# A change to a kernel

A Trainium2 kernel in raw Bass. Each change is traced through the code before it is run; then its result is given, and at the end why.

## The inputs

From the reference program:

~~~python
kernel_name = 'mk_prb_d2_jaxref_r8_9daaf6'
~~~

The reference program's inputs, by name, type and shape:

~~~text
L0_attn_encodings: float32 [8, 512, 128]
L0_attn_attn_w: float32 [384, 128]
L0_attn_attn_b: float32 [384]
L0_attn_out_w: float32 [128, 128]
L0_attn_out_b: float32 [128]
L0_ffn_w_fc: float32 [512, 128]
L0_ffn_b_fc: float32 [512]
L0_ffn_w_proj: float32 [128, 512]
L0_ffn_b_proj: float32 [128]
L1_attn_Wq: float32 [128, 128]
L1_attn_Wkv: float32 [256, 128]
L1_attn_Wo: float32 [128, 128]
L1_ffn_Wg: float32 [8, 128, 512]
L1_ffn_Wu: float32 [8, 128, 512]
L1_ffn_Wd: float32 [8, 512, 128]
~~~

## The kernel

This version passes the check below. Parts that the changes do not touch are left out, as marked.

~~~python
from contextlib import ExitStack
import numpy as np
import concourse.bass as bass
from concourse import mybir
F32 = mybir.dt.float32
F32R = mybir.dt.float32r
BF16 = mybir.dt.bfloat16
U32 = mybir.dt.uint32
ALU = mybir.AluOpType
ACT = mybir.ActivationFunctionType
AX = mybir.AxisListType
B, N, D = 8, 512, 128
HEADS, HD = 16, 8
P = 128
NT = N // P
PAIRS = HEADS // 2
STEPS = PAIRS * B
FFN = 512
NC = FFN // P
EXPERTS = 8
QBLK = 32
PARTS = 3
STACK = PARTS * PARTS * HD
MSTACK = 2 * 2 * HD
AHEAD = 3
K_SLOTS = (1, 0, 1, 2, 0, 1)
WHOLE_SLOT, SHALLOW_SLOT = 1, 0
MROW, MROWS = 96, 4
NEG = -1.0e30
LN_EPS = 1e-5
DEN_EPS = 1e-8
MAGIC = 1.5 * 2.0 ** 20
TINY = 2.0 ** -126
PAIR_ROWS = 2 * HD
HEADS_OF_PAIR = 2
VW = 32
PV_COLS = 2 * NT * HD
START = 2
UNITS = [[(0, 0, 0)], [(1, 0, 0)], [(0, 1, 0), (0, 3, 384)], [(1, 1, 0), (1, 3, 384)], [(0, 2, 0), (1, 2, 256)]]
NU = len(UNITS)
def width(kb):
    return N - P * kb
def credit(eng, sems):
    for sem in sems:
        eng.sem_inc(sem, START)
def wait(eng, sem, count):
    eng.wait_ge(sem, count + START)
def hold(eng, sem, count):
    wait(eng, sem, count)
    eng.nop(nofuse=True)
def windows(ap, n):
    return bass.AP(tensor=ap.tensor, offset=ap.offset, ap=[[PAIR_ROWS * N, n], [N, n * PAIR_ROWS], [1, N]])
def heads_of(attn, b, t):
    return attn[:, 2 * PV_COLS:].rearrange("p (u b t c) -> p u b t c", u=PAIRS, b=B, t=NT)[:, :, b, t, :]
class Steps:
    def __init__(self, eng, sem, base=0):
        self.eng, self.sem, self.base, self.n = eng, sem, base, 0
    def inc(self, ins):
        self.n += 1
        return ins.then_inc(self.sem, 1)
    def ready(self):
        hold(self.eng, self.sem, self.base + self.n)
def build(nc, x, wq0, wk0, wv0, bq0, bk0, bv0, wo0, bo0, w_fc, b_fc, w_proj, b_proj,
          wq1, wk1, wv1, wo1, wg, wu, wd, out):
    q_d = nc.dram_tensor("q_parts_d", [STEPS + AHEAD, PARTS, PAIR_ROWS, N], BF16, kind="Internal").ap()
    k_d = nc.dram_tensor("k_parts_d", [STEPS + AHEAD, len(K_SLOTS), PAIR_ROWS, N], BF16, kind="Internal").ap()
    v_d = nc.dram_tensor("v_d", [STEPS, P, PV_COLS], F32, kind="Internal").ap()
    x1_d = nc.dram_tensor("x1_d", [B, P, NT * D], F32, kind="Internal").ap()
    fb_d = nc.dram_tensor("fc_bias_parts_d", [PARTS, FFN], BF16, kind="Internal").ap()
    with ExitStack() as keep:
        def sb(name, shape, dt, stack=keep):
            return stack.enter_context(nc.sbuf_tensor(name, shape, dt))
        ident = sb("ident", [P, P], F32)
        identb = sb("identb", [P, P], BF16)
        attn = sb("attn", [P, (STEPS + 2) * PV_COLS], F32)
        banks = [keep.enter_context(nc.psum_tensor(f"bank{i}", [P, N], F32)) for i in range(8)]
        xT = sb("xT_hi", [P, B * N], F32R), sb("xT_lo", [P, B * N], F32R)
        with ExitStack() as early:
            xs = sb("xs", [P, B * N], F32, early)
            project(nc, 0, xs, xT, ident, identb, attn, banks, q_d, k_d, v_d, x1_d, fb_d,
                    (wq0, wk0, wv0, bq0, bk0, bv0), None, (x, w_fc, b_fc, w_proj, b_proj, bo0))
            attend(nc, 0, xT, None, None, identb, ident, attn, banks, q_d, k_d, v_d)
            project(nc, 1, xs, xT, ident, identb, attn, banks, q_d, k_d, v_d, x1_d, fb_d,
                    (wq1, wk1, wv1, None, None, None), wo0, None)
        acc = sb("acc", [P, B * N], F32)
        attend(nc, 1, xT, acc, (wg, wu, wd), identb, ident, attn, banks, q_d, k_d, v_d)
        finish(nc, acc, ident, attn, banks, x1_d, wo1, out)
def project(nc, layer, xs, xT, ident, identb, attn, banks, q_d, k_d, v_d, x1_d, fb_d, w, wo_in, ffn):
    wq_in, wk_in, wv_in, bq_in, bk_in, bv_in = w
    scale = float(HD) ** -0.5
    first = layer == 0
    with ExitStack() as ctx:
        L = f"p{layer}_"
        def sb(name, shape, dt=F32):
            return ctx.enter_context(nc.sbuf_tensor(L + name, shape, dt))
        def sem(name):
            return ctx.enter_context(nc.semaphore(L + name))
# ... lines 98 to 114 left out
        dve_step, pool_step = sem("dve_step"), sem("pool_step")
        T_bank, Q_bank, K_bank, V_bank = banks[0:4]
        if first:
            x_dram, wfc_in, bfc_in, wpj_in, bpj_in, bo_in = ffn
# ... lines 119 to 135 left out
            h_ready, gelu_ready, y_ready, y_added = sem("h_ready"), sem("gelu_ready"), sem("y_ready"), sem("y_added")
            H_banks, QT_bank, Y_bank = banks[4:6], banks[6], banks[7]
            QT = QT_bank[:, 0:N // 2].bitcast(BF16)
            NQ = 1 + NT
            WQ = 2
        else:
            wo = sb("wo", [P, D])
            at, atT = sb("at", [P, NT, D]), sb("atT", [P, N])
            at_ready, atr_ready, atT_ready, ao_ready = sem("at_ready"), sem("atr_ready"), sem("atT_ready"), sem("ao_ready")
            x1_ready, x1_out = sem("x1_ready"), sem("x1_out")
            hi_x_ready, lo_x_ready = sem("hi_x_ready"), sem("lo_x_ready")
            AT_bank, AO_bank = banks[4:6]
        STORES = 16 * (PARTS + len(K_SLOTS))
        n_weights = (3 + 3 + 2 + 1 + 2) if first else 4
# ... lines 150 to 209 left out
                def shift(src, n, buf):
                    wait(pool, magic_ready, n + 1)
                    nc.gpsimd.tensor_tensor(
                        shifted[:, buf, :].rearrange("p (g k) -> p g k", k=QBLK), src,
                        magic[:, buf, :].unsqueeze(2).to_broadcast([P, 16, QBLK]), ALU.add).then_inc(shifted_ready, 1)
# ... lines 215 to 243 left out
        def _(dve):
            def magic_of(src, n, buf, steps):
                nc.vector.tensor_reduce(amax[:, buf, :], src, AX.X, ALU.max, apply_absolute_value=True).then_inc(dve_step, 1)
                steps.n += 1
                steps.ready()
                steps.inc(nc.vector.tensor_scalar(amax[:, buf, :].bitcast(U32), amax[:, buf, :].bitcast(U32), 0x7F800000, None,
                                                  ALU.bitwise_and))
                steps.ready()
                nc.vector.tensor_scalar(magic[:, buf, :], amax[:, buf, :], TINY, MAGIC, ALU.max, ALU.mult).then_inc(magic_ready, 1)
            def unshift(n, buf, turned):
                wait(dve, shifted_ready, n + 1)
                wait(dve, qT_ready, turned)
                nc.vector.tensor_tensor(
                    quant[:, buf, :].rearrange("p (g k) -> p g k", k=QBLK),
                    shifted[:, buf, :].rearrange("p (g k) -> p g k", k=QBLK),
                    magic[:, buf, :].unsqueeze(2).to_broadcast([P, 16, QBLK]), ALU.subtract).then_inc(quant_ready, 1)
# ... lines 260 to 282 left out
            def body(b):
# ... lines 284 to 298 left out
                st.ready()
                nc.vector.tensor_scalar(veps[:, :], mv[:, :, 1], LN_EPS, None, ALU.add).then_inc(var_ready, 1)
                wait(dve, rstd_ready, b + 1)
                wait(dve, tr_ready, b)
# ... lines 303 to 316 left out
                wait(dve, qkv_ready, 3 * b + 2)
                nc.vector.tensor_scalar(qk32[:, 1, :], K_bank[:, :], bk[:, :], None, ALU.add).then_inc(qk32_ready, 1)
                wait(dve, qkv_ready, 3 * b + 3)
                wait(dve, v_out, 16 * b)
# ... lines 321 to 333 left out
            DVE_STEPS = 2 * NT + 2 * (1 + NT) if first else 2 * NT
# ... lines 335 to 338 left out
        def _(act):
# ... lines 340 to 343 left out
            with act.Fori(0, B) as b:
# ... lines 345 to 367 left out
                else:
                    def hT(t):
                        wait(act, qT_ready, WQ + NQ * b + 2 + t)
                        nc.scalar.activation(hqT[:, t % 2, :, :].rearrange("p c n -> p (c n)"), QT, ACT.Copy).then_inc(qT_copied, 1)
                    for t in range(NT):
                        buf = (t + 1) % 2
                        wait(act, h_ready, NT * b + t + 1)
                        wait(act, shifted_ready, WQ + NQ * b + (t if t >= 2 else t - 1))
                        nc.scalar.activation(gelu[:, buf, :], H_banks[t % 2][:, :], ACT.Gelu).then_inc(gelu_ready, 1)
                        if t == 1:
# ... lines 378 to 384 left out
        def _(pe):
            def turn(n, buf):
                wait(pe, quant_ready, n + 1)
                wait(pe, qT_copied, n)
                for c in range(NC):
                    ins = nc.tensor.transpose(QT[:, bass.ts(c, P)], quant[:, buf, bass.ts(c, P)], identb[:, :])
                ins.then_inc(qT_ready, 1)
# ... lines 392 to 399 left out
            with pe.Fori(0, B) as b:
                if not first:
                    wait(pe, at_ready, b + 1)
                    for t in range(NT):
# ... lines 404 to 406 left out
                    for t in range(NT):
                        ins = nc.tensor.matmul(AO_bank[:, bass.ts(t, D)], atT[:, bass.ts(t, P)], wo[:, :], start=True, stop=True)
                    ins.then_inc(ao_ready, 1)
                wait(pe, xn_ready, b + 1)
                wait(pe, xnT_ready, b)
                if not first:
                    wait(pe, hi_x_ready, b)
                for t in range(NT):
# ... lines 415 to 417 left out
                wait(pe, qk32_ready, 2 * b)
                nc.tensor.matmul(Q_bank[:, :], wq[:, :], xnT[:, :], start=True, stop=True).then_inc(qkv_ready, 1)
                nc.tensor.matmul(K_bank[:, :], wk[:, :], xnT[:, :], start=True, stop=True).then_inc(qkv_ready, 1)
                wait(pe, v_ready, b)
                for t in range(NT):
                    ins = nc.tensor.matmul(V_bank[:, bass.ts(t, D)], xnT[:, bass.ts(t, P)], wv[:, :], start=True, stop=True)
                ins.then_inc(qkv_ready, 1)
                if first:
# ... lines 426 to 428 left out
                    def fc(t):
                        wait(pe, gelu_ready, NT * b + t - 1 if t else NT * b)
                        nc.tensor.matmul(H_banks[t % 2][:, :], xqT[:, bass.ts(t, P)], wfc[:, :], start=True, stop=False)
                        nc.tensor.matmul(H_banks[t % 2][:, :], onesb[:, :], bfc[:, :], start=False, stop=True).then_inc(h_ready, 1)
                    def proj(t):
                        wait(pe, qT_copied, WQ + NQ * b + 2 + t)
                        y = Y_bank[:, bass.ts(t, D)]
                        nc.tensor.matmul(y, ones[0:2, :], out_bias[:, :], start=True, stop=False)
                        for c in range(NC):
                            ins = nc.tensor.matmul(y, hqT[:, t % 2, c, :], wpj[:, c, :], start=False, stop=c == NC - 1)
                        if t == NT - 1:
                            ins.then_inc(y_ready, 1)
# ... lines 441 to 447 left out
def attend(nc, layer, xT, acc, experts, identb, ident, attn, banks, q_d, k_d, v_d):
    moe = experts is not None
    with ExitStack() as ctx:
        L = f"a{layer}_"
        def sb(name, shape, dt=F32):
            return ctx.enter_context(nc.sbuf_tensor(L + name, shape, dt))
        def sem(name):
            return ctx.enter_context(nc.semaphore(L + name))
        qs, ks = sb("qs", [P, 2, 2, N], BF16), sb("ks", [P, 2, 2, N], BF16)
        qm, km = sb("qm", [P, 2, 2, N], BF16), sb("km", [P, 2, 2, N], BF16)
        E = sb("E", [P, 2, NU, N])
        vin, V = sb("vin", [P, 2, NT, 2, HD]), sb("V", [P, 2, NT, 2, VW])
        mask = sb("mask", [P, N], BF16)
        mx = sb("mx", [P, 2, NT, 2])
        nm = sb("nm", [P, NT, 2, 2], BF16)
        O = sb("O", [P, N])
# ... lines 464 to 466 left out
        v_in = sem("v_in")
        S_ready, S_used, T_ready, exp_done = sem("S_ready"), sem("S_used"), sem("T_ready"), sem("exp_done")
        nm_ready, mT_ready, mrow_ready = sem("nm_ready"), sem("mT_ready"), sem("mrow_ready")
        masked, V_ready, pv_done, O_copied = sem("masked"), sem("V_ready"), sem("pv_done"), sem("O_copied")
        oT_ready, oT_used = sem("oT_ready"), sem("oT_used")
        T_banks, pv_bank = banks[2:4], banks[4]
        MASKS = 3
        if moe:
# ... lines 475 to 477 left out
            RH = 4
# ... lines 479 to 483 left out
            h_hi_ready, h_lo_ready, acc_ready, acc_added = (sem(n) for n in ("h_hi_ready", "h_lo_ready", "acc_ready", "acc_added"))
            g_bank, u_bank, d_bank = banks[5:8]
            UG = 2 * NC
            LAG = 3
        SETUP = 7 + 2 * HEADS_OF_PAIR
        ZEROS = 2 * RH + 3 if moe else 0
        def all_steps(eng, step):
            if not moe:
                with eng.Fori(0, STEPS // 2) as f:
                    for k in range(2):
                        step(f, k, None, 0, None)
                return
            with eng.Fori(0, EXPERTS // 2) as u:
                for s in range(2):
                    for k in range(2):
                        step(u * B + s * (B // 2), k, k, s, u)
                    with eng.Fori(1, B // 2) as c:
                        for k in range(2):
                            step(u * B + s * (B // 2) + c, k, 2 * c + k, s, u)
        def S_bank(s, j):
            return banks[(7 * s + 2 + j) % 2 if moe else (NU * s + j) % 2]
        def O_bank(s):
            return banks[7 * s % 2] if moe else banks[5]
        def M_bank(s):
            bank = banks[(7 * s + 1) % 2] if moe else banks[6]
            return bank[MROW:MROW + MROWS, 0:N // 2].bitcast(BF16)
        block = ctx.enter_context(nc.Block())
        @block.sync
        def _(sp):
            def load_k(dst, buf, i, n, slot, done):
                sp.dma_start(dst[0:n * n * HD, buf, :, :], windows(k_d[i, slot:slot + n + 1], n)).then_inc(done[buf], 16)
            def load_q(dst, buf, i, n, done):
                src = q_d[i, 0:n, :, :].rearrange("(o a) r t -> o (a r) t", o=1).to_broadcast([n, n * PAIR_ROWS, N])
                sp.dma_start(dst[0:n * n * HD, buf, :, :], src).then_inc(done[buf], 16)
            def load_whole(buf, i):
                load_q(qs, buf, i, PARTS, whole_in)
                load_k(ks, buf, i, PARTS, WHOLE_SLOT, whole_in)
            def load_shallow(buf, i):
                load_q(qm, buf, i, 2, shallow_in)
                load_k(km, buf, i, 2, SHALLOW_SLOT, shallow_in)
            def load_expert(x):
                sp.dma_start(wst[:, 0, :], wg_in[x]).then_inc(w_in, 16)
                sp.dma_start(wst[:, 1, :], wu_in[x]).then_inc(w_in, 16)
                sp.dma_start(wst[:, 2, :].rearrange("p (c n) -> p c n", c=NC), wd_in[x].rearrange("(c p) n -> p c n", p=P)).then_inc(w_in, 16)
# ... lines 528 to 532 left out
            if moe:
                load_expert(0)
            wait(sp, S_ready, NU)
            load_shallow(0, 2)
            if moe:
                wait(sp, w_lo_ready, 3)
                load_expert(1)
            def step(f, k, b, s, u):
                i, o = 2 * f + k, 1 - k
                if k == 0:
                    hold(sp, V_ready, i)
                    sp.dma_start(vin[:, :, :, :, :].rearrange("p k t h d -> p k (t h d)"),
                                 v_d[bass.ds(i, 2)].rearrange("k p c -> p k c")).then_inc(v_in, 16)
                hold(sp, T_ready, NU * i)
                load_whole(o, i + 1)
                hold(sp, S_ready, NU * (i + 2))
                load_shallow(o, i + 3)
                if moe and isinstance(b, int) and b == 1:
                    hold(sp, w_lo_ready, 3 * (2 * u + s + 2))
                    load_expert((u + 1) % (EXPERTS // 2) * 2 + s)
            all_steps(sp, step)
            for buf, n in ((0, STEPS // 2 + 2), (1, STEPS // 2 + 1)):
                wait(sp, shallow_in[buf], 32 * n)
            wait(sp, whole_in[0], 32 * (STEPS // 2 + 1))
            if moe:
                sp.wait_ge(w_in, 48 * (EXPERTS + 2))
        @block.gpsimd
        def _(pool):
            credit(pool, [V_ready, masked] + ([h_lo_ready, w_lo_ready] if moe else []))
            nc.gpsimd.memset(qm[:, :, :, :], 0.0).then_inc(setup, 1)
            nc.gpsimd.memset(km[:, :, :, :], 0.0).then_inc(setup, 1)
            nc.gpsimd.memset(qs[:, :, :, :], 0.0).then_inc(setup, 1)
            nc.gpsimd.memset(ks[:, :, :, :], 1.0).then_inc(setup, 1)
            nc.gpsimd.memset(mask[:, :], 0.0).then_inc(setup, 1)
            nc.gpsimd.memset(E[:, 1, :, :], 1.0).then_inc(setup, 1)
            pool.wait_ge(setup, 6)
            nc.gpsimd.affine_select(out=mask[:, N - P:N], in_=mask[:, N - P:N], compare_op=ALU.is_ge, fill=NEG,
                                    base=0, pattern=[[-1, P]], channel_multiplier=1).then_inc(setup, 1)
            for head in range(HEADS_OF_PAIR):
# ... lines 572 to 589 left out
            def keep_causal(part, blocks):
                nc.gpsimd.affine_select(out=part, in_=part, compare_op=ALU.is_ge, fill=0.0, base=0,
                                        pattern=[[0, blocks], [1, P]], channel_multiplier=-1).then_inc(masked, 1)
            def lo(f, n):
                hold(pool, h_hi_ready, UG * f + n + 1)
                nc.gpsimd.tensor_tensor(h_lo[:, n % RH, :], h[:, n % RH, :], h_hi[:, n % RH, :].bitcast(F32),
                                        ALU.subtract).then_inc(h_lo_ready, 1)
            def split(x, buf):
                for m in range(3):
                    hold(pool, w_hi_ready, 3 * x + m + 1)
                    nc.gpsimd.tensor_tensor(w_lo[:, buf, m, :], wst[:, m, :], w_hi[:, buf, m, :].bitcast(F32),
                                            ALU.subtract).then_inc(w_lo_ready, 1)
            def step(f, k, b, s, u):
                i = 2 * f + k
                if moe and isinstance(b, int) and b == 1:
                    split(2 * u + s + 1, 1 - s)
                if k == 0:
                    hold(pool, v_in, 16 * (f + 1))
                hold(pool, pv_done, i)
                nc.gpsimd.tensor_copy(V[:, k, :, :, 0:HD], vin[:, k, :, :, :]).then_inc(V_ready, 1)
                if moe:
                    lo(f, NC * k)
                hold(pool, exp_done, NU * i + 4)
                keep_causal(E[:, k, 0:4, 0:P], 4)
                keep_causal(E[:, k, 2:4, N - P:N], 2)
                if moe:
                    lo(f, NC * k + 1)
                hold(pool, exp_done, NU * i + 5)
                keep_causal(E[:, k, 4, :].rearrange("p (h q) -> p h q", h=2)[:, :, 0:P], 2)
                if moe:
                    lo(f, NC * k + 2)
                    lo(f, NC * k + 3)
# ... lines 622 to 625 left out
        def _(act):
            credit(act, [exp_done, mrow_ready, O_copied] + ([w_hi_ready, tanh_ready, h_hi_ready] if moe else []))
            def copy_mrow(s, k, i):
                wait(act, mT_ready, i + 1)
                nc.scalar.activation(qs[MROW:MROW + MROWS, k, :, :], M_bank(s).unsqueeze(1).to_broadcast([MROWS, HEADS_OF_PAIR, N]),
                                     ACT.Copy).then_inc(mrow_ready, 1)
            def split(x, buf):
                act.wait_ge(w_in, 48 * (x + 1))
                for m in range(3):
                    nc.scalar.activation(w_hi[:, buf, m, :], wst[:, m, :], ACT.Copy).then_inc(w_hi_ready, 1)
            if moe:
                split(0, 0)
            act.wait_ge(setup, SETUP)
            copy_mrow(1, 0, 0)
            def step(f, k, b, s, u):
                i = 2 * f + k
                def tanh(n):
                    wait(act, g_ready, UG * f + n + 1)
                    nc.scalar.activation(h[:, n % RH, :], g_bank[:, :], ACT.Tanh, scale=0.5).then_inc(tanh_ready, 1)
                def hi(n):
                    wait(act, h_ready, UG * f + n + 1)
                    nc.scalar.activation(h_hi[:, n % RH, :], h[:, n % RH, :], ACT.Copy).then_inc(h_hi_ready, 1)
                def exp(j):
                    wait(act, T_ready, NU * i + j + 1)
                    nc.scalar.activation(E[:, k, j, :], T_banks[(NU * k + j) % 2][:, :], ACT.Exp).then_inc(exp_done, 1)
                def outputs():
                    wait(act, oT_ready, i + 1)
                    wait(act, pv_done, i + 1)
                    nc.scalar.activation(O[:, :], pv_bank[:, :], ACT.Copy).then_inc(O_copied, 1)
                if moe:
                    n = NC * k
                    tanh(n)
                    exp(0)
                    exp(1)
                    hi(n)
                    tanh(n + 1)
                    copy_mrow(k, 1 - k, i + 1)
                    exp(2)
                    outputs()
                    hi(n + 1)
                    tanh(n + 2)
                    exp(3)
                    hi(n + 2)
                    tanh(n + 3)
                    exp(4)
                    hi(n + 3)
                    if isinstance(b, int) and b == 0:
                        wait(act, acc_ready, i + 1)
                        split(2 * u + s + 1, 1 - s)
                else:
                    exp(0)
                    exp(1)
                    copy_mrow(k, 1 - k, i + 1)
                    exp(2)
                    outputs()
                    exp(3)
                    exp(4)
            all_steps(act, step)
            wait(act, oT_ready, STEPS + 1)
            wait(act, pv_done, STEPS + 1)
            nc.scalar.activation(O[:, :], pv_bank[:, :], ACT.Copy).then_inc(O_copied, 1)
        @block.vector
        def _(dve):
            nc.vector.memset(O[:, :], 1.0).then_inc(O_set, 1)
            nc.vector.memset(pv_bank[:, :], 0.0).then_inc(O_set, 1)
            credit(dve, [S_used, nm_ready, oT_used, dve_step] + ([silu_ready, h_ready, acc_added] if moe else []))
            dve.wait_ge(setup, SETUP)
            def maxima(s, pair, j):
                hold(dve, S_ready, NU * pair + j + 1)
                for head, kb, col in UNITS[j]:
                    w = width(kb)
                    scores = S_bank(s, j)[:, col:col + w]
                    ins = nc.vector.tensor_tensor_reduce(scores, scores, mask[:, N - w:N], 1.0, NEG,
                                                         ALU.add, ALU.max, mx[:, s, NT - 1 - kb, head:head + 1])
                ins.then_inc(S_used, 1)
            def negate(k, pair, st):
                wait(dve, S_used, NU * (pair + 1))
                wait(dve, mT_ready, pair)
                st.inc(nc.vector.tensor_scalar(nm[:, :, 0, :], mx[:, k, :, :], -1.0, None, ALU.mult))
            def negate_rest(k, st):
                st.ready()
                nc.vector.scalar_tensor_tensor(nm[:, :, 1, :], mx[:, k, :, :], -1.0, nm[:, :, 0, :],
                                               ALU.mult, ALU.subtract).then_inc(nm_ready, 1)
            def sum_blocks_odd(k, i, st):
                wait(dve, oT_ready, i + 1)
                st.inc(nc.vector.tensor_copy(odd[:, :, :, :], blocks(k)[:, :, 2:4, 0:HD + 1]))
            def sum_blocks(k, i, st):
                st.ready()
                nc.vector.tensor_tensor(num[:, :, :, :], blocks(k)[:, :, 0:2, 0:HD + 1], odd[:, :, :, :], ALU.add).then_inc(oT_used, 1)
            def add_eps(i, st):
                wait(dve, oT_used, i + 1)
                st.inc(nc.vector.tensor_scalar(num[:, :, :, HD], num[:, :, :, HD], DEN_EPS, None, ALU.add))
            def invert(i, st):
                if moe:
                    st.ready()
                else:
                    wait(dve, oT_used, i + 1)
                st.inc(nc.vector.reciprocal(rden[:, :, :], num[:, :, :, HD]))
            def divide(i, st):
                st.ready()
                st.inc(nc.vector.tensor_tensor(attn[:, bass.ts(i, PV_COLS)].rearrange("p (t h d) -> p t h d", t=NT, h=2),
                                               num[:, :, :, 0:HD], rden[:, :, :].unsqueeze(3).to_broadcast([P, NT, 2, HD]), ALU.mult))
            def blocks(k):
                return O_bank(k)[:, :].rearrange("p (t k c) -> p t k c", t=NT, k=4)
            def normalize(k, i, st):
                sum_blocks_odd(k, i, st)
                sum_blocks(k, i, st)
                if moe:
                    add_eps(i, st)
                invert(i, st)
                divide(i, st)
            def silu(f, n):
                hn = h[:, n % RH, :]
                wait(dve, tanh_ready, UG * f + n + 1)
                nc.vector.scalar_tensor_tensor(hn, hn, 1.0, g_bank[:, :], ALU.add, ALU.mult).then_inc(silu_ready, 1)
            def product(f, n):
                hn = h[:, n % RH, :]
                wait(dve, u_ready, UG * f + n + 1)
                wait(dve, silu_ready, UG * f + n + 1)
                nc.vector.tensor_tensor(hn, hn, u_bank[:, :], ALU.mult).then_inc(h_ready, 1)
            def add_acc(n, b):
                wait(dve, acc_ready, n + 1)
                a = acc[:, bass.ts(b, N)]
                nc.vector.scalar_tensor_tensor(a, d_bank[:, :], 0.5, a, ALU.mult, ALU.add).then_inc(acc_added, 1)
            st = Steps(dve, dve_step)
            for pair in range(2):
                for j in range(NU):
                    maxima(pair, pair, j)
                if pair == 0:
                    negate(0, 0, st)
                    negate_rest(0, st)
            before = st.n
            DVE_STEPS = 1 + 3 + moe
            def step(f, k, b, s, u):
                i, n = 2 * f + k, NC * k
                st = Steps(dve, dve_step, before + i * DVE_STEPS)
                if moe:
                    silu(f, n)
                    negate(1 - k, i + 1, st)
                    product(f, n)
                    negate_rest(1 - k, st)
                    sum_blocks_odd(k, i, st)
                    silu(f, n + 1)
                    sum_blocks(k, i, st)
                    product(f, n + 1)
                    add_eps(i, st)
                    silu(f, n + 2)
                    invert(i, st)
                    product(f, n + 2)
                    divide(i, st)
                    maxima(k, i + 2, 0)
                    maxima(k, i + 2, 1)
                    silu(f, n + 3)
                    add_acc(i, B - 1 if isinstance(b, int) and b == 0 else b - 1)
                    product(f, n + 3)
                    for j in range(2, NU):
                        maxima(k, i + 2, j)
                else:
                    negate(1 - k, i + 1, st)
                    negate_rest(1 - k, st)
                    maxima(k, i + 2, 0)
                    sum_blocks_odd(k, i, st)
                    maxima(k, i + 2, 1)
                    sum_blocks(k, i, st)
                    maxima(k, i + 2, 2)
                    invert(i, st)
                    maxima(k, i + 2, 3)
                    divide(i, st)
                    maxima(k, i + 2, 4)
                assert st.n == DVE_STEPS
            if moe:
                dve.wait_ge(setup, SETUP + ZEROS)
            all_steps(dve, step)
            if moe:
                add_acc(STEPS, B - 1)
            st = Steps(dve, dve_step, before + STEPS * DVE_STEPS)
            normalize(0, STEPS, st)
            normalize(0, STEPS + 1, st)
        @block.tensor
        def _(pe):
            credit(pe, [S_ready, T_ready, mT_ready, pv_done, oT_ready] + ([g_ready, u_ready, acc_ready] if moe else []))
            def S(s, pair, j, g):
                if j == 0:
                    wait(pe, shallow_in[s], 32 * (g + 1))
                if not moe or j >= 2:
                    wait(pe, S_used, NU * pair + j - 1)
                elif j == 0:
                    wait(pe, oT_used, pair - 1)
                else:
                    wait(pe, mrow_ready, pair)
                for head, kb, col in UNITS[j]:
                    w, q0 = width(kb), P * (NT - 1 - kb)
                    ins = nc.tensor.matmul(S_bank(s, j)[:, col:col + w], qm[:, s, head, q0:q0 + P], km[:, s, head, 0:w],
                                           start=True, stop=True)
                ins.then_inc(S_ready, 1)
            def maxima_rows(s, pair):
                wait(pe, nm_ready, pair + 1)
                wait(pe, mrow_ready, pair)
                for t in range(NT):
                    ins = nc.tensor.transpose(M_bank(s)[:, bass.ts(t, P)], nm[:, t, :, :].rearrange("p r h -> p (r h)"), identb[:, :],
                                              tile_position=(0, MROW))
                ins.then_inc(mT_ready, 1)
            def outputs(s, i, last=False):
                wait(pe, O_copied, i)
                wait(pe, oT_used, i)
                if moe and not last:
                    wait(pe, S_used, NU * (i + 2) - 1)
                for t in range(NT):
                    ins = nc.tensor.transpose(O_bank(s)[:, bass.ts(t, P)], O[:, bass.ts(t, P)], ident[:, :])
                ins.then_inc(oT_ready, 1)
            def PV(k, i):
                wait(pe, masked, MASKS * i)
                wait(pe, V_ready, i)
                wait(pe, O_copied, i)
                place = {(head, kb): (j, col) for j, unit in enumerate(UNITS) for head, kb, col in unit}
                for tiles in ((0, 1), (3, 2)):
                    for kb in tiles:
                        for head in range(2):
                            (j, col), blk, w = place[head, kb], head + (2 if kb in (1, 2) else 0), width(kb)
                            ins = nc.tensor.matmul(pv_bank[VW * blk:VW * (blk + 1), N - w:N], V[:, k, kb, head, :],
                                                   E[:, k, j, col:col + w], start=kb in (0, 1), stop=kb in (3, 2))
                ins.then_inc(pv_done, 1)
            pe.wait_ge(O_set, 2)
            pe.wait_ge(setup, SETUP)
            pe.wait_ge(V_set, 2)
            for pair in range(2):
                for j in range(NU):
                    if moe and pair == 1 and j == 0:
                        wait(pe, S_used, NU - 1)
                    S(pair, pair, j, 0)
                if pair == 0:
                    maxima_rows(1, 0)
            def down(n, r, weights, start, last):
                hi_w, lo_w = w_hi[:, weights, 2, bass.ts(n, P)], w_lo[:, weights, 2, bass.ts(n, P)]
                nc.tensor.matmul(d_bank[:, :], hi_w, h_hi[:, r, :], start=start, stop=False)
                nc.tensor.matmul(d_bank[:, :], lo_w, h_hi[:, r, :], start=False, stop=False)
                ins = nc.tensor.matmul(d_bank[:, :], hi_w, h_lo[:, r, :], start=False, stop=last)
                if last:
                    ins.then_inc(acc_ready, 1)
            def step(f, k, b, s, u):
                i = 2 * f + k
                def T(j):
                    if j == 0:
                        wait(pe, whole_in[k], 32 * (f + 1))
                        wait(pe, mrow_ready, i + 1)
                    wait(pe, exp_done, NU * i + j - 1)
                    for head, kb, col in UNITS[j]:
                        w = width(kb)
                        ins = nc.tensor.matmul(T_banks[(NU * k + j) % 2][:, col:col + w], ks[:, k, head, bass.ts(kb, P)],
                                               qs[:, k, head, N - w:N], start=True, stop=True)
                    ins.then_inc(T_ready, 1)
                def S_next(j):
                    S(k, i + 2, j, f + 1)
                def gate_up(n):
                    xh, xl = xT[0][:, bass.ts(b, N)], xT[1][:, bass.ts(b, N)]
                    for m, bank, ready, freed in ((0, g_bank, g_ready, silu_ready), (1, u_bank, u_ready, h_ready)):
                        wait(pe, freed, UG * f + NC * k + n)
                        hi_w, lo_w = w_hi[:, s, m, bass.ts(n, P)], w_lo[:, s, m, bass.ts(n, P)]
                        nc.tensor.matmul(bank[:, :], hi_w, xh, start=True, stop=False)
                        nc.tensor.matmul(bank[:, :], lo_w, xh, start=False, stop=False)
                        nc.tensor.matmul(bank[:, :], hi_w, xl, start=False, stop=True).then_inc(ready, 1)
                def down_late(n):
                    m = n - LAG
                    wait(pe, h_lo_ready, LAG + UG * f + NC * k + m + 1)
                    if m == 0:
                        wait(pe, acc_added, i + 1)
                    before = m < 0 and isinstance(b, int) and b == 0
                    down(m % NC, m % NC, 1 - s if before else s, m == 0, m == -1)
                if moe:
                    if isinstance(b, int) and b == 0:
                        wait(pe, w_lo_ready, 3 * (2 * u + s + 1))
                    gate_up(0)
                    outputs(k, i)
                    T(0)
                    T(1)
                    down_late(0)
                    gate_up(1)
                    maxima_rows(k, i + 1)
                    PV(1 - k, i)
                    T(2)
                    down_late(1)
                    gate_up(2)
                    S_next(0)
                    T(3)
                    S_next(1)
                    down_late(2)
                    gate_up(3)
                    S_next(2)
                    T(4)
                    S_next(3)
                    down_late(3)
                    S_next(4)
                else:
                    T(0)
                    T(1)
                    S_next(0)
                    maxima_rows(k, i + 1)
                    S_next(1)
                    outputs(k, i)
                    T(2)
                    S_next(2)
                    PV(1 - k, i)
                    T(3)
                    S_next(3)
                    T(4)
                    S_next(4)
            if moe:
                pe.wait_ge(setup, SETUP + ZEROS)
                down(0, 0, 1, True, False)
            all_steps(pe, step)
            if moe:
                for n in range(1, NC):
                    wait(pe, h_lo_ready, LAG + NC * (STEPS - 1) + n + 1)
                    down(n, n, 1, False, n == NC - 1)
            outputs(0, STEPS)
            PV(1, STEPS)
            outputs(0, STEPS + 1, last=True)
def finish(nc, acc, ident, attn, banks, x1_d, wo_in, out):
    with ExitStack() as ctx:
        def sb(name, shape, dt=F32):
            return ctx.enter_context(nc.sbuf_tensor("f_" + name, shape, dt))
        def sem(name):
            return ctx.enter_context(nc.semaphore("f_" + name))
        wo, x1 = sb("wo", [P, D]), sb("x1", [P, B * N])
        at, accs, atT = sb("at", [P, 2, NT, D]), sb("accs", [P, 2, N]), sb("atT", [P, 2, N])
        y = sb("y", [P, B * N])
        w_in, x1_in, at_ready, accs_ready, atr_ready = (sem(n) for n in ("w_in", "x1_in", "at_ready", "accs_ready", "atr_ready"))
        atT_ready, ao_ready, y_ready, y_out = (sem(n) for n in ("atT_ready", "ao_ready", "y_ready", "y_out"))
        block = ctx.enter_context(nc.Block())
        @block.sync
        def _(sp):
            credit(sp, [at_ready, accs_ready, atr_ready, atT_ready, ao_ready, y_ready])
            sp.dma_start(wo[:, :], wo_in).then_inc(w_in, 16)
            sp.dma_start(x1[:, :].rearrange("p (b n) -> p b n", b=B), x1_d.rearrange("b p n -> p b n")).then_inc(x1_in, 16)
            out_t = out.rearrange("b (t p) d -> b p t d", p=P)
            with sp.Fori(0, B) as b:
                hold(sp, y_ready, b + 1)
                sp.dma_start(out_t[b], y[:, bass.ts(b, N)].rearrange("p (t d) -> p t d", t=NT)).then_inc(y_out, 16)
            sp.wait_ge(y_out, 16 * B)
        @block.vector
        def _(dve):
            def gather(b, k):
                for t in range(NT):
                    ins = nc.vector.tensor_copy(at[:, k, t, :].rearrange("p (u c) -> p u c", u=PAIRS), heads_of(attn, b, t))
                ins.then_inc(at_ready, 1)
                nc.vector.tensor_copy(accs[:, k, :], acc[:, bass.ts(b, N)]).then_inc(accs_ready, 1)
            def add(b, k):
                wait(dve, ao_ready, b + 1)
                nc.vector.tensor_tensor(y[:, bass.ts(b, N)], banks[2 + k][:, :], x1[:, bass.ts(b, N)], ALU.add).then_inc(y_ready, 1)
            gather(0, 0)
            dve.wait_ge(x1_in, 16)
# ... lines 977 to 984 left out
        def _(act):
            with act.Fori(0, B // 2) as i:
                for k in range(2):
                    wait(act, atr_ready, 2 * i + k + 1)
                    nc.scalar.activation(atT[:, k, :], banks[k][:, :], ACT.Copy).then_inc(atT_ready, 1)
        @block.tensor
        def _(pe):
            pe.wait_ge(w_in, 16)
            with pe.Fori(0, B // 2) as i:
                for k in range(2):
                    b = 2 * i + k
                    wait(pe, at_ready, b + 1)
                    for t in range(NT):
                        ins = nc.tensor.transpose(banks[k][:, bass.ts(t, P)], at[:, k, t, :], ident[:, :])
                    ins.then_inc(atr_ready, 1)
                    wait(pe, atT_ready, b + 1)
                    wait(pe, accs_ready, b + 1)
                    wait(pe, y_ready, b)
                    for t in range(NT):
                        o = banks[2 + k][:, bass.ts(t, D)]
                        nc.tensor.matmul(o, atT[:, k, bass.ts(t, P)], wo[:, :], start=True, stop=False)
                        ins = nc.tensor.matmul(o, accs[:, k, bass.ts(t, P)], ident[:, :], start=False, stop=True)
                    ins.then_inc(ao_ready, 1)
def kernel(L0_attn_encodings, L0_attn_attn_w, L0_attn_attn_b, L0_attn_out_w, L0_attn_out_b, L0_ffn_w_fc, L0_ffn_b_fc,
# ... lines 1009 to 1025 left out
    arrays = {k: np.ascontiguousarray(a) for k, a in arrays.items()}
    nc = bacc.Bacc("TRN2", target_bir_lowering=False, num_devices=1)
    aps = {k: nc.dram_tensor(k + "_in", a.shape, mybir.dt.from_np(a.dtype), kind="ExternalInput").ap() for k, a in arrays.items()}
    aps["out"] = nc.dram_tensor("out_0", (B, N, D), F32, kind="ExternalOutput").ap()
    build(nc, **aps)
    r = run_bass_kernel_spmd(nc, [{k + "_in": a for k, a in arrays.items()}], core_ids=[0])
    return r.results[0]["out_0"]
~~~

## The check

Each version is built for the chip and then run in the instruction-level simulator with its race detector on. The run must end, and the outputs must be finite and agree with the reference within bounds. A version can fail by a data race, a semaphore race, a deadlock, NaN or inf, wrong values, a read of memory that it has not written, or a refusal by the build. The simulator fills memory that was never written with NaN and refuses most reads of bytes that still belong to an earlier tile.

## Change 1, to the kernel above

~~~diff
--- before.py
+++ after.py
@@ -38,6 +38,7 @@
 START = 2
 UNITS = [[(0, 0, 0)], [(1, 0, 0)], [(0, 1, 0), (0, 3, 384)], [(1, 1, 0), (1, 3, 384)], [(0, 2, 0), (1, 2, 256)]]
 NU = len(UNITS)
+EARLY = 3
 def width(kb):
     return N - P * kb
 def credit(eng, sems):
@@ -501,11 +502,11 @@
                         for k in range(2):
                             step(u * B + s * (B // 2) + c, k, 2 * c + k, s, u)
         def S_bank(s, j):
-            return banks[(7 * s + 2 + j) % 2 if moe else (NU * s + j) % 2]
+            return banks[(7 * s + (4 + j if j < EARLY else 7 + j - EARLY)) % 2 if moe else (NU * s + j) % 2]
         def O_bank(s):
-            return banks[7 * s % 2] if moe else banks[5]
+            return banks[(7 * s + 2) % 2] if moe else banks[5]
         def M_bank(s):
-            bank = banks[(7 * s + 1) % 2] if moe else banks[6]
+            bank = banks[(7 * s + 3) % 2] if moe else banks[6]
             return bank[MROW:MROW + MROWS, 0:N // 2].bitcast(BF16)
         block = ctx.enter_context(nc.Block())
         @block.sync
@@ -636,6 +637,7 @@
             if moe:
                 split(0, 0)
             act.wait_ge(setup, SETUP)
+            nc.scalar.activation(E[:, 0, 0, 0:1], mask[:, 0:1], ACT.Exp)
             copy_mrow(1, 0, 0)
             def step(f, k, b, s, u):
                 i = 2 * f + k
@@ -659,11 +661,11 @@
                     exp(1)
                     hi(n)
                     tanh(n + 1)
-                    copy_mrow(k, 1 - k, i + 1)
                     exp(2)
                     outputs()
                     hi(n + 1)
                     tanh(n + 2)
+                    copy_mrow(k, 1 - k, i + 1)
                     exp(3)
                     hi(n + 2)
                     tanh(n + 3)
@@ -675,8 +677,8 @@
                 else:
                     exp(0)
                     exp(1)
+                    exp(2)
                     copy_mrow(k, 1 - k, i + 1)
-                    exp(2)
                     outputs()
                     exp(3)
                     exp(4)
@@ -749,7 +751,7 @@
                 nc.vector.scalar_tensor_tensor(a, d_bank[:, :], 0.5, a, ALU.mult, ALU.add).then_inc(acc_added, 1)
             st = Steps(dve, dve_step)
             for pair in range(2):
-                for j in range(NU):
+                for j in range(NU if pair == 0 else 2 if moe else EARLY):
                     maxima(pair, pair, j)
                 if pair == 0:
                     negate(0, 0, st)
@@ -759,39 +761,45 @@
             def step(f, k, b, s, u):
                 i, n = 2 * f + k, NC * k
                 st = Steps(dve, dve_step, before + i * DVE_STEPS)
+                def next_maxima(j):
+                    if j < (2 if moe else EARLY):
+                        maxima(k, i + 2, j)
+                    else:
+                        maxima(1 - k, i + 1, j)
                 if moe:
                     silu(f, n)
+                    next_maxima(2)
+                    product(f, n)
+                    next_maxima(3)
+                    silu(f, n + 1)
+                    next_maxima(4)
                     negate(1 - k, i + 1, st)
-                    product(f, n)
+                    product(f, n + 1)
                     negate_rest(1 - k, st)
                     sum_blocks_odd(k, i, st)
-                    silu(f, n + 1)
+                    silu(f, n + 2)
                     sum_blocks(k, i, st)
-                    product(f, n + 1)
+                    product(f, n + 2)
                     add_eps(i, st)
-                    silu(f, n + 2)
+                    add_acc(i, B - 1 if isinstance(b, int) and b == 0 else b - 1)
+                    silu(f, n + 3)
                     invert(i, st)
-                    product(f, n + 2)
+                    next_maxima(0)
+                    product(f, n + 3)
                     divide(i, st)
-                    maxima(k, i + 2, 0)
-                    maxima(k, i + 2, 1)
-                    silu(f, n + 3)
-                    add_acc(i, B - 1 if isinstance(b, int) and b == 0 else b - 1)
-                    product(f, n + 3)
-                    for j in range(2, NU):
-                        maxima(k, i + 2, j)
+                    next_maxima(1)
                 else:
+                    next_maxima(3)
+                    next_maxima(4)
                     negate(1 - k, i + 1, st)
+                    sum_blocks_odd(k, i, st)
                     negate_rest(1 - k, st)
-                    maxima(k, i + 2, 0)
-                    sum_blocks_odd(k, i, st)
-                    maxima(k, i + 2, 1)
                     sum_blocks(k, i, st)
-                    maxima(k, i + 2, 2)
+                    next_maxima(0)
                     invert(i, st)
-                    maxima(k, i + 2, 3)
+                    next_maxima(1)
                     divide(i, st)
-                    maxima(k, i + 2, 4)
+                    next_maxima(2)
                 assert st.n == DVE_STEPS
             if moe:
                 dve.wait_ge(setup, SETUP + ZEROS)
@@ -829,7 +837,7 @@
                 wait(pe, O_copied, i)
                 wait(pe, oT_used, i)
                 if moe and not last:
-                    wait(pe, S_used, NU * (i + 2) - 1)
+                    wait(pe, S_used, NU * (i + 1) + 4)
                 for t in range(NT):
                     ins = nc.tensor.transpose(O_bank(s)[:, bass.ts(t, P)], O[:, bass.ts(t, P)], ident[:, :])
                 ins.then_inc(oT_ready, 1)
@@ -849,9 +857,9 @@
             pe.wait_ge(setup, SETUP)
             pe.wait_ge(V_set, 2)
             for pair in range(2):
-                for j in range(NU):
-                    if moe and pair == 1 and j == 0:
-                        wait(pe, S_used, NU - 1)
+                for j in range(NU if pair == 0 else EARLY):
+                    if moe and j < 2:
+                        wait(pe, S_used, NU * pair)
                     S(pair, pair, j, 0)
                 if pair == 0:
                     maxima_rows(1, 0)
@@ -875,7 +883,10 @@
                                                qs[:, k, head, N - w:N], start=True, stop=True)
                     ins.then_inc(T_ready, 1)
                 def S_next(j):
-                    S(k, i + 2, j, f + 1)
+                    if j < EARLY:
+                        S(k, i + 2, j, f + 1)
+                    else:
+                        S(1 - k, i + 1, j, None)
                 def gate_up(n):
                     xh, xl = xT[0][:, bass.ts(b, N)], xT[1][:, bass.ts(b, N)]
                     for m, bank, ready, freed in ((0, g_bank, g_ready, silu_ready), (1, u_bank, u_ready, h_ready)):
@@ -895,40 +906,40 @@
                     if isinstance(b, int) and b == 0:
                         wait(pe, w_lo_ready, 3 * (2 * u + s + 1))
                     gate_up(0)
-                    outputs(k, i)
+                    S_next(3)
                     T(0)
                     T(1)
                     down_late(0)
+                    S_next(4)
                     gate_up(1)
-                    maxima_rows(k, i + 1)
+                    outputs(k, i)
+                    T(2)
                     PV(1 - k, i)
-                    T(2)
                     down_late(1)
                     gate_up(2)
+                    maxima_rows(k, i + 1)
+                    T(3)
+                    down_late(2)
+                    gate_up(3)
                     S_next(0)
+                    T(4)
+                    S_next(1)
+                    down_late(3)
+                    S_next(2)
+                else:
+                    T(0)
+                    S_next(3)
+                    T(1)
+                    S_next(4)
+                    outputs(k, i)
+                    T(2)
+                    maxima_rows(k, i + 1)
+                    S_next(0)
+                    PV(1 - k, i)
                     T(3)
                     S_next(1)
-                    down_late(2)
-                    gate_up(3)
+                    T(4)
                     S_next(2)
-                    T(4)
-                    S_next(3)
-                    down_late(3)
-                    S_next(4)
-                else:
-                    T(0)
-                    T(1)
-                    S_next(0)
-                    maxima_rows(k, i + 1)
-                    S_next(1)
-                    outputs(k, i)
-                    T(2)
-                    S_next(2)
-                    PV(1 - k, i)
-                    T(3)
-                    S_next(3)
-                    T(4)
-                    S_next(4)
             if moe:
                 pe.wait_ge(setup, SETUP + ZEROS)
                 down(0, 0, 1, True, False)
~~~

### Trace

1. The hunks, in order.
- `EARLY = 3` is a new constant.
- `S_bank`, `O_bank` and `M_bank` get new formulas in the moe layer, with the same bank parities as before; layer 0 keeps its formulas.
- ACT gains `nc.scalar.activation(E[:, 0, 0, 0:1], mask[:, 0:1], ACT.Exp)` with no increment.
- ACT `copy_mrow` moves later, both layers.
- The DVE prelude does fewer maxima for pair 1: 2 in moe, 3 otherwise.
- DVE `step` is reordered around `next_maxima`.
- PE `outputs` waits `S_used` at `NU * (i + 1) + 4` instead of `NU * (i + 2) - 1`.
- The PE prelude does 3 units for pair 1 and has a new `S_used` wait.
- `S_next` is split between pairs i+1 and i+2, and PE `step` is reordered.

2. Banks in moe. For s=0, S units 0..4 use banks 0,1,0,1,0, O uses 0, M uses 1. For s=1, S uses 1,0,1,0,1, O uses 1, M uses 0. PE order at k=0: S(1,3) bank 0, S(1,4) bank 1, O(0) 0, M(0) 1, S(0,0) 0, S(0,1) 1, S(0,2) 0. At k=1: 1,0,1,0,1,0,1. Strict alternation holds across steps, so each use must wait for the consumer of the use two before it.

3. Do the waits cover that? S unit 2 waits `S_used` NU*pair+1, the reader of unit 0. Unit 3 waits +2 and unit 4 waits +3, both right. `outputs` waits NU*(i+1)+4, the reader of unit 3. `maxima_rows` waits `nm_ready` i+2, set after `negate` waited `S_used` NU*(i+2), the reader of unit 4. S unit 0 of pair i+2 waits `oT_used` i+1, and unit 1 waits `mrow_ready` i+2. The Trainium skill says two engines in one bank and quadrant at once raise a collision; every reuse here is semaphore-ordered in steady state.

4. The prelude in moe. Pair 0 uses banks 0,1,0,1,0, then `maxima_rows(1, 0)` uses bank 0 after `nm_ready` 1. Pair 1 unit 0 goes to bank 1 after `S_used` 5; unit 1 to bank 0 after `mrow_ready` 1; unit 2 to bank 1 after `S_used` 6. DVE supplies 5, then 7. The first trip's S_next(3) waits 7, which is met.

5. The new Exp. Is `mask` written? ACT has passed `act.wait_ge(setup, SETUP)`, and mask's memset and select both count in `setup`. Its E byte is rewritten by `exp(0)` in step 0, which waits `T_ready`; T(0) waits `mrow_ready` 1, incremented by the later `copy_mrow(1, 0, 0)` on the same ACT queue. The skill gives ACT a strict FIFO queue; completion order rests on that later increment, as with the unmarked first copies in `gather`. PV in step 0 reads `E[:, 1]`, not `E[:, 0]`. No fault found there.

6. Layer 0 order. Banks (5s+j)%2 alternate through the unchanged sequence of pairs and units. DVE prelude reaches `S_used` 8; step 0 does units 3 and 4 of pair 1 (9, 10), `negate` waits 10, then pair 2 units 0..2. PE S_next(3) waits 7, S_next(4) waits 8. `sum_blocks_odd` before `negate_rest` makes the hold cover two `dve_step` increments, both issued. Step total 4 matches `DVE_STEPS`. `outputs` has no `S_used` wait in this layer, so its tail asks for nothing from maxima.

7. Loads. SP holds `S_ready` NU*(i+2) before `load_shallow(o, i+3)`. S_next(4) in step i brings exactly that count, so buffer o is free; the data are needed in step i+1. No cycle.

8. A middle moe step i for cycles. gate_up(1) waits silu 0 and product 0; DVE reaches them after unit 2 of pair i+1, whose S was issued the step before. S_next(4) precedes gate_up(1), so unit 4 can run before product n+1. `negate_rest` precedes `sum_blocks_odd`, and `maxima_rows` follows gate_up(2). `add_acc(i)` waits `acc_ready` i+1 from down_late(2), which needs only earlier `h_lo` work; gate_up(3) follows it. S_next(1) waits `copy_mrow`, which ACT reaches after tanh(n+2). Five `dve_step` increments match `DVE_STEPS`. The steady state advances.

9. h reuse. tanh(n+1) follows gate_up(1), which follows down_late(0), which waits the old `lo` of that slot; the pairs (gate_up(2), down_late(1)) and (gate_up(3), down_late(2)) still stand in that order. Closed by `wait(pe, h_lo_ready, LAG + UG * f + NC * k + m + 1)`.

10. The tail in moe. After `all_steps`, PE runs the last `down` calls, then `outputs(0, STEPS)` with `last=False`. So `if moe and not last: wait(pe, S_used, NU * (i + 1) + 4)` runs with i = 64: 5*65+4 = 329 beyond the credit. How many increments exist? The loop has 4*2*(1+3)*2 = 64 steps. DVE prelude gives 5+2 = 7, and each step gives five `next_maxima`, so 7 + 320 = 327.

11. Does any later line supply the missing two? Step 63 ends with `next_maxima(1)`, that is pair 65 unit 1, count 5*65+2 = 327. After the loop DVE has only `add_acc(STEPS, B - 1)` and two `normalize` calls; neither increments `S_used`. PE has issued S for pair 65 unit 2 but DVE never consumes it, and units 3 and 4 of pair 65 are never issued. The START credit of 2 is on both sides: PE waits for 331, the semaphore stops at 329.

12. Cross-check with the earlier code: 10 + 320 = 330 increments against a wait of 5*66-1 = 329, which was met. The new constant fits steps 0..63 but not the call after the loop. PE stops before its transposes, `oT_ready` never reaches 65, so ACT's `wait(act, oT_ready, STEPS + 1)` and DVE's `normalize(0, STEPS, st)` stop too.

13. Weighing. Steps 2 to 9 show no earlier race in the printed lines; the left-out lines do not hold any DVE or PE code of the attend tail. The stall at the end of the second attention layer holds on every schedule. The forecast is a hang, with PE in `outputs(0, STEPS)` waiting on `S_used`.

Verdict before the run: it deadlocks (chance of passing: 3 in 100).

### Result

The version deadlocked.

~~~text
DeadlockException: Deadlock detected!
simulate(): machine quiescent with 14 timeline(s) still parked — deadlock:
  The program has branches, so an instruction said to be still to come may never run.
  Core 0: PE is stuck at I-5549 (Matmult, kernel.py:842): a1_S_used (Sem192) is 329 and must be >= 331. Everything found on this core that adds to it has run; DVE I-6224 (ISA, kernel.py:700) is the last in program order.
  Core 0: SP is stuck at I-5582 (EventSemaphore): barrier_Pool_Activation_PE_DVE_SP_release (Sem97) is 0 and must be >= 1. PL I-5585 (EventSemaphore) would add 4, but comes 1 instruction after I-5584, where PL is stuck; 1 more instruction would add to it.
  Core 0: DVE is stuck at I-4191 (TensorCopy, kernel.py:713): a1_oT_ready (Sem202) is 66 and must be >= 67. PE I-5552 (Matmult, kernel.py:842) would add 1, but comes 3 instructions after I-5549, where PE is stuck; 1 more instruction would add to it.
  Core 0: ACT is stuck at I-3282 (EventSemaphore, just before 
~~~

## Trying a fix

Steps 10 to 12 found it: PE at line 842 needs `a1_S_used` 331, 329 beyond the credit, but it ends at 329. The tail's `O_bank(0)` last held pair 65 unit 1, so that call needs `NU * (i + 1) + 2`; step calls keep 4.

~~~diff
--- before.py
+++ after.py
@@ -834,9 +834,9 @@
                                               tile_position=(0, MROW))
                 ins.then_inc(mT_ready, 1)
-            def outputs(s, i, last=False):
+            def outputs(s, i, last=False, used=4):
                 wait(pe, O_copied, i)
                 wait(pe, oT_used, i)
                 if moe and not last:
-                    wait(pe, S_used, NU * (i + 1) + 4)
+                    wait(pe, S_used, NU * (i + 1) + used)
                 for t in range(NT):
                     ins = nc.tensor.transpose(O_bank(s)[:, bass.ts(t, P)], O[:, bass.ts(t, P)], ident[:, :])
@@ -949,5 +949,5 @@
                     wait(pe, h_lo_ready, LAG + NC * (STEPS - 1) + n + 1)
                     down(n, n, 1, False, n == NC - 1)
-            outputs(0, STEPS)
+            outputs(0, STEPS, used=2)
             PV(1, STEPS)
             outputs(0, STEPS + 1, last=True)
~~~

The tail now waits for 327 beyond the credit, or 329 in the semaphore, which is exactly the last `next_maxima(1)`, the reader of bank 0. Unit 2 of pair 65 lies in bank 1, which no later instruction of the block reads or writes. The final `outputs` waits `oT_used` 65, as before. The remaining risk is a fault that the hang hid, in the tail or `finish`, or wrong values; the counts recounted leave that unlikely. Chance of passing: 88 in 100.

The patched version passed the check.

The run confirms that the tail no longer stalls and that the outputs agree; the patched version was not run on a chip. The patch cures the fault: `used=2` makes the tail wait for the last reader of bank 0, while the calls in `step` keep 4. It gives up no overlap and no part of the change. The call with `last=True` needs no mending, since `oT_used` orders it. As no run tested a hunk alone, none is proven alone.

## Why change 1 failed

The code decides this case: a wait that frees a bank must cover the last reader that the program really runs there, and may ask only for increments that can come before that call. In `step` this is unit 3 of pair i+1, but the tail has no `S_next(3)` before its call. Before the change, `maxima(k, i + 2, j)` ran for all units in every step, so the tail's wait named unit 3 of pair 65, which had been read.

A chip would hang too: nothing in the code raises the semaphore again, and the Trainium skill's page on debugging hangs names unsatisfiable semaphore waits as a cause (not run).

The trace in hindsight. The forecast was right, and steps 10 and 11 decided it. Step 8 is false in "DVE reaches them after unit 2 of pair i+1": of silu 0 and product 0, only the product comes after unit 2, as `silu(f, n)` stands before `next_maxima(2)`; its no-cycle finding stands. Step 12's earlier margin, 330 against 329, recounts, but its "The new constant" blames the wrong hunk: `NU * (i + 1) + 4` equals the old `NU * (i + 2) - 1` for every `i`. The change left the wait at 329 and lowered the increments from 330 to 327, by running three maxima fewer in the prelude. The failing run already showed that all five maxima of each moe step had completed, since `S_used` reached its full count. The patched version keeps the bank parities, the added Exp and the reordering, and passed, which agrees with steps 2 to 9 finding no fault there. Step 9's match of `down_late` to an old `lo` takes `LAG` starting increments of `h_lo_ready` that no printed line makes, so they likely stand in left-out lines; the deadlock count rests on printed lines and the message.

To carry over. When a software-pipelined loop moves producer work between prelude and steps, recount every wait reached after the loop with the final index; a formula right for each trip, even one whose value did not change, can ask after the loop for increments that the program no longer makes.
